# A change to a kernel

A Trainium2 kernel in Tile for eight cores. Each change is traced through the code before it is run; then its result is given, and at the end why.

## The inputs

From the reference program:

~~~python
kernel_name = 'mk_seq_preln_d1_jaxref_r8_7ce3b1'
~~~

The reference program's inputs, by name, type and shape, before any split over the cores:

~~~text
L0_attn_x: bfloat16 [4, 1024, 128]
L0_attn_Wqkv: bfloat16 [128, 384]
L0_attn_Wout: bfloat16 [128, 128]
L0_ffn_group_centroids: bfloat16 [8, 128]
L0_ffn_expert_centroids: bfloat16 [32, 128]
L0_ffn_bias: bfloat16 [32]
L0_ffn_wg: bfloat16 [32, 128, 256]
L0_ffn_wu: bfloat16 [32, 128, 256]
L0_ffn_wd: bfloat16 [32, 256, 128]
L0_ffn_sg: bfloat16 [128, 256]
L0_ffn_su: bfloat16 [128, 256]
L0_ffn_sd: bfloat16 [256, 128]
~~~

## The kernel

This version passes the check below. Parts that the changes do not touch are left out, as marked.

~~~python
import numpy as np
import ml_dtypes
import concourse.bass as bass
from concourse import mybir
BF = mybir.dt.bfloat16
F32 = mybir.dt.float32
OP = mybir.AluOpType
AF = mybir.ActivationFunctionType
ET = mybir.EngineType
AX = mybir.AxisListType.X
NC = 8
NJ = 8
H, HD = 16, 8
E, G, K = 32, 8, 4
CAP = 640
EPS = 1e-5
LN2 = float(np.log(2.0))
SAFE = (60.0 * 8 ** 0.5 / 128) ** 2
DBG = None
def input_shard_spec():
    return {}
def _bf(a):
    return np.ascontiguousarray(a).astype(ml_dtypes.bfloat16)
def _tables():
# ... lines 25 to 27 left out
    w = np.arange(128)[None, None, None, :]
    pos = (par * 8 + c) * 64 - 64 + w
    ang = pos * (10000.0 ** (-(p % 4) / 4.0))
    cos, sin = np.cos(ang), np.sin(ang)
    sc = 1.0 / np.sqrt(8.0)
    q = np.arange(64)[None, None, None, :]
    mask = ((p <= q + 64) & (p >= q + 1)) & ((par * 8 + c > 0) | (p >= 64))
    percore = np.concatenate([
        (cos[..., 64:] * sc).reshape(NC, 128, 128), (sin[..., 64:] * sc).reshape(NC, 128, 128),
        cos.reshape(NC, 128, 256), sin.reshape(NC, 128, 256),
        np.broadcast_to(mask, (NC, 128, 2, 64)).reshape(NC, 128, 128)], axis=2)
    i128 = np.arange(128)
    blk = 4 * (np.arange(4)[:, None] // 2) + i128[None, :] // 32
    jj = np.arange(NJ)[None, :, None, None]
    rr = np.arange(NC)[None, None, :, None]
    cc = np.arange(NC)[:, None, None, None]
    mt = ((8 * jj + rr) < (8 * blk.reshape(1, 1, 1, 512) + cc)) & (rr != cc)
    mt = mt.reshape(NC, NJ, NC * 512)
    tri = (i128[:, None] < i128[None, :])
    trii = (i128[:, None] <= i128[None, :])
    bsel = (blk.T[:, :, None] == np.arange(8)[None, None, :])
    iotat = np.broadcast_to(np.arange(512)[None, :] - 256, (128, 512))
    big = 128 * np.eye(128)
    full, wide, half = (np.concatenate([np.arange(k) - 128, np.arange(128 - k) - 128]) for k in (128, 96, 64))
    iotas = np.broadcast_to(np.concatenate([full] * 4 + [wide] * 4 + [half] * 4)[None, :], (128, 1536))
    caps = np.broadcast_to(np.concatenate([np.full(n, k - 128.5) for n, k in ((12, 128), (6, 96), (8, 64), (6, 32))])[None, :],
                           (128, 32))
    tokc = np.broadcast_to((np.arange(4)[None, :, None] * 128 + i128[:, None, None] - 256), (128, 4, 32)).reshape(128, 128)
    glob = np.concatenate([tri, trii, np.ones((128, 128)), bsel.reshape(128, 32), iotat, tokc, tri - big, trii,
                           tri, tri - big, iotas], axis=1)
    hm = ((i128[:, None] // 8) % 4 == np.arange(4)[None, :])
    e32 = np.arange(32)
    f32 = np.concatenate([np.eye(128), hm, np.ones((128, 1)), np.broadcast_to(-e32[None, :], (128, 32)), -(i128 % 32)[:, None],
                          np.broadcast_to(e32[None, :], (128, 32)), caps], axis=1).astype(np.float32)
    maskq = np.where(mask.transpose(0, 2, 3, 1), 0.0, -1e30)
    maskq = np.concatenate([maskq, maskq], axis=2).transpose(0, 2, 1, 3).reshape(NC, 128, 256)
    return _bf(maskq), _bf(percore), _bf(mt), _bf(glob), _bf(np.concatenate([np.eye(128), i128[:, None] % 64 == np.arange(64)[None, :],
                                                                 np.ones((128, 1)), i128[:, None] // 8 == i128[None, :] // 8, (i128 % 32)[:, None]], axis=1)), f32
def kernel(tc, ins, outs):
    nc = tc.nc
    maskq_d, percore_d, mt_d, glob_d, id_d, f32_d = [nc.inline_tensor(a, name=n) for a, n in zip(
        _tables(), ("t_maskq", "t_percore", "t_mt", "t_glob", "t_id", "t_f32"))]
    def dbg(name, ap, dt):
        if DBG is None:
            return
        t = nc.dram_tensor("dbg_" + name, list(ap.shape), dt)
        nc.sync.dma_start(out=t[tuple(slice(None) for _ in ap.shape)], in_=ap)
        DBG[name] = "dbg_" + name
    pid = nc.partition_id()
    x = ins["L0_attn_x"][:, :, :].rearrange("b t d -> (b t) d")
    out = outs[0][:, :, :].rearrange("b t d -> (b t) d")
    with tc.sbuf_pool(name="const", bufs=1) as cst, tc.sbuf_pool(name="keep", bufs=1) as keep, \
            tc.sbuf_pool(name="work", bufs=1) as wk, tc.psum_pool(name="ps", bufs=1) as ps:
        def bank(tag, bufs=2, dt=F32):
            return ps.tile([128, 512 if dt == F32 else 1024], dt, name="b" + tag, tag=tag, bufs=bufs)
        xw = keep.tile([128, NJ, 128], BF, name="xw")
        xo = keep.tile([128, 4, 128], BF, name="xo")
        xb = x.rearrange("(j n) d -> n j d", n=512)
        xh = x[448:4032, :].rearrange("(j n) d -> n j d", n=512)
        xz = x[0:1024, :]
        own = bass.ds(pid * 64, 64)
        nc.sync.dma_start(out=xw[64:128, :, :], in_=xb[own, :, :])
        nc.scalar.dma_start(out=xw[0:64, 1:8, :], in_=xh[own, :, :])
        nc.scalar.dma_start(out=xw[0:64, 0, :], in_=xz[bass.ds(((pid + 7) % 8) * 64, 64), :])
        ident_t = cst.tile([128, 322], BF, name="ident_t")
        nc.sync.dma_start(out=ident_t[:], in_=id_d[:, :])
        wqkv = cst.tile([128, 384], BF, name="wqkv")
        nc.sync.dma_start(out=wqkv[:], in_=ins["L0_attn_Wqkv"][:, :])
        pc = cst.tile([128, 896], BF, name="pc")
        nc.scalar.dma_start(out=pc[:], in_=percore_d[bass.ds(pid, 1), :, :].rearrange("o p f -> (o p) f"))
        f32t = cst.tile([128, 230], F32, name="f32t")
        nc.sync.dma_start(out=f32t[:], in_=f32_d[:, :])
        wout = cst.tile([128, 128], BF, name="wout")
        nc.sync.dma_start(out=wout[:], in_=ins["L0_attn_Wout"][:, :])
        xo4 = x.rearrange("(a s n) d -> s n a d", s=4, n=512)
        for s in range(4):
            nc.sync.dma_start(out=xo[s * 32:s * 32 + 32, :, :].rearrange("u (a b) d -> u a (b d)", b=2),
                              in_=xo4[s, own, :, :].rearrange("(u b) a d -> u a b d", b=2))
        cent = cst.tile([40, 128], BF, name="cent")
        nc.sync.dma_start(out=cent[0:32, :], in_=ins["L0_ffn_expert_centroids"][:, :])
        nc.sync.dma_start(out=cent[32:40, :], in_=ins["L0_ffn_group_centroids"][:, :])
        biasb = cst.tile([128, 32], BF, name="biasb")
        nc.sync.dma_start(out=biasb[:], in_=ins["L0_ffn_bias"][:].unsqueeze(0).broadcast_to([128, 32]))
        glob = cst.tile([128, 3104], BF, name="glob")
        nc.sync.dma_start(out=glob[:], in_=glob_d[:, :])
        mt = cst.tile([8, 8, 512], BF, name="mt")
        nc.sync.dma_start(out=mt[:].rearrange("p r f -> p (r f)"),
                          in_=mt_d[bass.ds(pid, 1), :, :].rearrange("o p f -> (o p) f"))
        sgu = cst.tile([128, 2, 256], BF, name="sgu")
        nc.sync.dma_start(out=sgu[:, 0, :], in_=ins["L0_ffn_sg"][:, :])
        nc.sync.dma_start(out=sgu[:, 1, :], in_=ins["L0_ffn_su"][:, :])
        sdw = cst.tile([128, 2, 128], BF, name="sdw")
        nc.sync.dma_start(out=sdw[:], in_=ins["L0_ffn_sd"][:, :].rearrange("(c p) d -> p c d", p=128))
        wall = cst.tile([128, E, 768], BF, name="wall")
        for q in range(8):
            es_ = slice(4 * q, 4 * q + 4)
            nc.sync.dma_start(out=wall[:, es_, 0:256], in_=ins["L0_ffn_wg"][es_, :, :].rearrange("e p h -> p e h"))
            nc.sync.dma_start(out=wall[:, es_, 256:512], in_=ins["L0_ffn_wu"][es_, :, :].rearrange("e p h -> p e h"))
            nc.sync.dma_start(out=wall[:, es_, 512:768].rearrange("p e (c d) -> p e c d", c=2),
                              in_=ins["L0_ffn_wd"][es_, :, :].rearrange("e (p c) d -> p e c d", c=2))
        tri, trii, ones = glob[:, 0:128], glob[:, 128:256], glob[:, 256:384]
        bsel = glob[:, 384:416].rearrange("p (i j) -> p i j", j=8)
        iotat = glob[:, 416:928]
# ... lines 131 to 138 left out
        bb = cst.tile([128, 2], F32, name="bb")
        nc.vector.memset(bb[:, 0:1], 20.0 * LN2)
        nc.vector.memset(bb[:, 1:2], EPS)
        warmt = cst.tile([128, 512], BF, name="warmt")
        nc.vector.memset(warmt[:].bitcast(F32), 0.0)
        vp = keep.tile([128, NJ, 8, 17], BF, name="vp")
        nc.gpsimd.memset(vp[:], 1.0)
        onz = keep.tile([128, NJ, 8, 2, 8], BF, name="onz")
        nc.gpsimd.memset(onz[:].rearrange("p j h t d -> p (j h t d)").bitcast(F32), 0.0)
        wrot = cst.tile([128, 256], BF, name="wrot")
        wv = wqkv[:, 0:256].rearrange("p (h two f) -> p h two f", two=2, f=4)
        wr = wrot[:].rearrange("p (h two f) -> p h two f", two=2, f=4)
        nc.gpsimd.tensor_scalar(out=wr[:, :, 0, :], in0=wv[:, :, 1, :], scalar1=-1.0, scalar2=0.0, op0=OP.mult, op1=OP.add)
        nc.gpsimd.tensor_copy(out=wr[:, :, 1, :], in_=wv[:, :, 0, :])
        cT = keep.tile([128, 40], F32, name="cT")
        x1 = keep.tile([128, 4, 128], F32, name="x1")
        xf = keep.tile([128, 4, 128], F32, name="xf")
        xfb = keep.tile([128, 4, 128], BF, name="xfb")
        xT = keep.tile([128, 512], BF, name="xT")
        tg = keep.tile([128, 4, 32, 2], BF, name="tg")
        tgu = keep.tile([128, 4, 32, 2], BF, name="tgu")
        hmz = keep.tile([128, 4], F32, name="hmz")
        fl = keep.tile([128, 4], F32, name="fl")
        c2 = keep.tile([128, 2], BF, name="c2")
        def warm(n):
            for _ in range(n):
                nc.tensor.matmul(bank("c")[:], warmt[:, 0:128], warmt[:], start=True, stop=True)
        def fill(n):
            w = bank("acc", 1)
            for _ in range(n):
                nc.tensor.matmul(w[:], warmt[:, 0:128], warmt[:], start=True, stop=True)
        def guard():
            wsq = wk.tile([128, 256], BF, name="wsq")
            nc.gpsimd.tensor_tensor(out=wsq[:], in0=wqkv[:, 0:256], in1=wqkv[:, 0:256], op=OP.mult)
            cs = bank("a")
            for n in range(2):
                nc.tensor.matmul(cs[:, n:n + 1], wsq[:, n * 128:n * 128 + 128], ident_t[:, 192:193], start=True, stop=True)
            nc.scalar.copy(out=c2[:], in_=cs[:, 0:2])
            return cs
        def guard2(cs):
            nc.tensor.matmul(cs[:, 2:4], ident_t[:, 193:321], c2[:], start=True, stop=True)
            nc.vector.tensor_copy(out=fl[:, 0:2], in_=cs[:, 2:4])
        def guard3():
            nc.vector.tensor_tensor(out=fl[:, 1:2], in0=fl[:, 0:1], in1=fl[:, 1:2], op=OP.mult)
            nc.vector.tensor_scalar(out=fl[:, 3:4], in0=fl[:, 1:2], scalar1=SAFE, scalar2=None, op0=OP.is_le)
            nc.vector.tensor_scalar(out=hmz[:], in0=hm, scalar1=fl[:, 3:4], scalar2=None, op0=OP.mult)
            nc.vector.tensor_scalar(out=fl[:, 0:1], in0=fl[:, 3:4], scalar1=-1.0, scalar2=1.0, op0=OP.mult, op1=OP.add)
        cn = keep.tile([40, 128], F32, name="cn")
        def centroids():
            csq = wk.tile([40, 128], F32, name="csq")
            cs = wk.tile([40, 4], F32, name="cs")
            nc.scalar.activation(csq[:], cent[:], AF.Square, accum_out=cs[:, 0:1])
            nc.vector.tensor_scalar(out=cs[:, 1:2], in0=cs[:, 0:1], scalar1=1e-24, scalar2=2.0 ** 40, op0=OP.max, op1=OP.mult)
            nc.scalar.activation(cs[:, 2:3], cs[:, 1:2], AF.Ln)
            nc.scalar.activation(cs[:, 3:4], cs[:, 2:3], AF.Exp, bias=bb[0:40, 0:1], scale=-0.5)
            nc.vector.tensor_scalar(out=cn[:], in0=cent[:], scalar1=cs[:, 3:4], scalar2=None, op0=OP.mult)
        def centroids2():
            ctp = bank("c")
            nc.tensor.transpose(ctp[:, 0:40], cn[:], identf[0:40, 0:40])
            nc.scalar.copy(out=cT[:], in_=ctp[:, 0:40])
        KT = keep.tile([128, NJ, 128], BF, name="KT")
        def queries():
            return wk.tile([128, NJ, 4, 64], BF, name="Qbd", tag="qbd", bufs=1)
        Qbd = [queries()]
        def probs():
            return wk.tile([128, NJ, H, 64], BF, name="P", tag="big", bufs=1)
        P = [probs()]
        def rope(dst, a, b, cos, sin, nb, n, eng):
            f = nb * n
            t1 = wk.tile([128, 512], BF, name="rt1", tag="rt1", bufs=3)
            t2 = wk.tile([128, 512], BF, name="rt2", tag="rt2", bufs=3)
            v3 = lambda t: t[:, 0:f].rearrange("p (b n) -> p b n", b=nb)
            bc = lambda t: t.unsqueeze(1).broadcast_to([128, nb, n])
            nc.vector.tensor_tensor(out=v3(t1), in0=v3(a), in1=bc(cos), op=OP.mult)
            nc.vector.tensor_tensor(out=v3(t2), in0=v3(b), in1=bc(sin), op=OP.mult)
            eng.tensor_tensor(out=dst, in0=t1[:, 0:f], in1=t2[:, 0:f], op=OP.add)
        class Half:
            def __init__(self, hf):
                self.hf = hf
                self.js = slice(hf * 4, hf * 4 + 4)
                self.st = wk.tile([128, 4, 6], F32, name="st", tag="st", bufs=2)
                self.mv = wk.tile([128, 4, 2], F32, name="mv", tag="mv", bufs=2)
                self.rs = wk.tile([128, 3, 4], F32, name="rs", tag="rs", bufs=2)
            def stats(self, lo, hi):
                for jj in range(lo, hi):
                    nc.vector.bn_stats(out=self.st[:, jj, :], in_=xw[:, self.hf * 4 + jj, :])
            def aggr(self):
                for jj in range(4):
                    nc.vector.bn_aggr(out=self.mv[:, jj, :], in_=self.st[:, jj, :])
            def rstd(self):
                nc.scalar.activation(self.rs[:, 0, :], self.mv[:, :, 1], AF.Ln, bias=bb[:, 1:2])
                nc.scalar.activation(self.rs[:, 1, :], self.rs[:, 0, :], AF.Exp, scale=-0.5)
            def shift(self):
                nc.vector.scalar_tensor_tensor(out=self.rs[:, 2, :], in0=self.mv[:, :, 0], scalar=-1.0, in1=self.rs[:, 1, :],
                                               op0=OP.mult, op1=OP.mult)
            def norm(self, pool):
                xn = wk.tile([128, 4, 128], BF, name="xn", tag="xn", bufs=2)
                tp = ps.tile([128, 1024], BF, name="tp", tag="acc", bufs=1)
# ... lines 237 to 244 left out
                self.xnT = wk.tile([128, 4, 128], BF, name="xnT", tag="xnT", bufs=2)
                nc.scalar.copy(out=self.xnT[:].rearrange("p j w -> p (j w)"), in_=tp[:, 0:512])
            def projq(self):
                qq = ps.tile([128, 512], F32, name="qq", tag="d", bufs=1)
                self.qa, self.qb = qq[:, 0:256], qq[:, 256:512]
                nc.tensor.matmul(self.qa[:, 0:256], wqkv[:, 0:128], self.xnT[:, :, 64:128], start=True, stop=True)
                nc.tensor.matmul(self.qb[:, 0:256], wrot[:, 0:128], self.xnT[:, :, 64:128], start=True, stop=True)
            def projk(self):
                self.ka, self.kb = bank("c"), bank("c")
                xall = self.xnT[:].rearrange("p j w -> p (j w)")
                nc.tensor.matmul(self.ka[:], wqkv[:, 128:256], xall, start=True, stop=True)
                nc.tensor.matmul(self.kb[:], wrot[:, 128:256], xall, start=True, stop=True)
            def projv(self):
                self.vb = ps.tile([128, 512], F32, name="vb", tag="b", bufs=2) if self.hf == 0 else \
                    ps.tile([128, 512], F32, name="vb", tag="acc", bufs=1)
                for jj in range(4):
                    nc.tensor.matmul(self.vb[:, jj * 128:jj * 128 + 128], self.xnT[:, jj, :], wqkv[:, 256:384], start=True, stop=True)
            def copyv(self):
                nc.scalar.copy(out=vp[:, self.js, :, 0:16], in_=self.vb[:].rearrange("p (j h c) -> p j h c", j=4, c=16))
            def ropeq(self):
                self.QT = wk.tile([128, 4, 64], BF, name="QT", tag="QT", bufs=2)
                rope(self.QT[:].rearrange("p j w -> p (j w)"), self.qa, self.qb, cosQ, sinQ, 2, 128, nc.vector)
            def split(self, hm, nscalar):
                for hh in range(4):
                    if hh < nscalar:
                        nc.scalar.activation(Qbd[0][:, self.js, hh, :], self.QT[:], AF.Copy, scale=hm[:, hh:hh + 1])
                    else:
                        nc.vector.tensor_scalar(out=Qbd[0][:, self.js, hh, :], in0=self.QT[:], scalar1=hm[:, hh:hh + 1], scalar2=None,
                                                op0=OP.mult)
            def ropek(self):
                rope(KT[:, self.js, :].rearrange("p j w -> p (j w)"), self.ka, self.kb, cosK, sinK, 2, 256, nc.vector)
# ... lines 276 to 289 left out
        def scores(ch, gs=range(4)):
            j = 2 * ch
            for g in gs:
                sT = bank("ab"[g % 2])
                for jj in range(2):
                    nc.tensor.matmul(sT[:, jj * 256:jj * 256 + 256], KT[g * 32:g * 32 + 32, j + jj, :],
                                     Qbd[0][g * 32:g * 32 + 32, j + jj, :, :].rearrange("p h q -> p (h q)"), start=True, stop=True)
                nc.scalar.activation(P[0][:, j:j + 2, g * 4:g * 4 + 4, :].rearrange("p j h q -> p j (h q)"),
                                     sT[:].rearrange("p (j f) -> p j f", j=2), AF.Exp)
                if (ch, g) in pooled:
                    mask(ch, g, nc.gpsimd)
        def mask(ch, g, eng):
            pv = P[0][:, 2 * ch:2 * ch + 2, g * 4:g * 4 + 4, :]
            eng.tensor_tensor(out=pv, in0=pv, in1=msk[:].unsqueeze(2).broadcast_to([128, 2, 4, 64]), op=OP.mult)
        def scores_max(ch):
            mq = wk.tile([128, 2, 128], BF, name="mq")
# ... lines 306 to 308 left out
            for j in (2 * ch, 2 * ch + 1):
                for g in range(4):
# ... lines 311 to 315 left out
                    sm_ = wk.tile([128, 2, 128], F32, name="sm_", tag="sm_", bufs=2)
                    nc.vector.tensor_tensor(out=sm_[:], in0=sq[:, 0:256].rearrange("p (h k) -> p h k", h=2),
                                            in1=mqs[-1][:, j % 2, :].unsqueeze(1).broadcast_to([128, 2, 128]), op=OP.add)
                    mx = wk.tile([128, 4, 2], F32, name="mx", tag="mx", bufs=2)
# ... lines 320 to 325 left out
                    pq = wk.tile([128, 2, 128], BF, name="pq", tag="pq", bufs=2)
# ... lines 327 to 332 left out
        def values(ch):
            oc = ps.tile([128, 2, 8, 17], F32, name="oc", tag="d", bufs=1)
# ... lines 335 to 339 left out
            rd = wk.tile([128, 2, 8], F32, name="rd", tag="rd", bufs=2)
# ... lines 341 to 345 left out
        def project_out(hf, act=False, gap=lambda: None):
# ... lines 347 to 350 left out
            aT = wk.tile([128, 256], BF, name="aT", tag="aT", bufs=2)
# ... lines 352 to 359 left out
        sm = keep.tile([128, 8, 4], F32, name="sm")
        es = keep.tile([128, 4, 32], F32, name="es")
        em = keep.tile([128, 4, 32], F32, name="em")
        t8 = keep.tile([128, 4, 8], F32, name="t8")
        used = keep.tile([128, 4, 32], BF, name="used")
        class Choice:
            def __init__(self, hf):
                self.hf = hf
                self.a = slice(hf * 2, hf * 2 + 2)
                self.mv = wk.tile([128, 2, 2], F32, name="mv2", tag="mv2", bufs=2)
                self.xfT = wk.tile([128, 256], F32, name="xfT", tag="xfT", bufs=2)
            def stats(self):
                st = wk.tile([128, 2, 6], F32, name="st2", tag="st2", bufs=2)
                for ii in range(2):
                    nc.vector.bn_stats(out=st[:, ii, :], in_=x1[:, self.hf * 2 + ii, :])
                for ii in range(2):
                    nc.vector.bn_aggr(out=self.mv[:, ii, :], in_=st[:, ii, :])
            def rstd(self):
                nc.scalar.activation(sm[:, 0, self.a], self.mv[:, :, 1], AF.Ln, bias=bb[:, 1:2])
                nc.scalar.activation(sm[:, 1, self.a], sm[:, 0, self.a], AF.Exp, scale=-0.5)
            def norm(self):
                xtp = bank("c")
                for ii in range(2):
                    i = self.hf * 2 + ii
                    nc.vector.tensor_scalar(out=xf[:, i, :], in0=x1[:, i, :], scalar1=self.mv[:, ii, 0:1], scalar2=sm[:, 1, i:i + 1],
                                            op0=OP.subtract, op1=OP.mult)
                    nc.tensor.transpose(xtp[:, ii * 128:ii * 128 + 128], xf[:, i, :], identf)
                nc.scalar.copy(out=self.xfT[:], in_=xtp[:, 0:256])
                nc.gpsimd.tensor_copy(out=xfb[:, self.a, :], in_=xf[:, self.a, :])
                nc.gpsimd.tensor_copy(out=xT[:, self.hf * 256:self.hf * 256 + 256], in_=self.xfT[:])
            def length(self):
                a = self.a
                nc.vector.tensor_tensor(out=sm[:, 2, a], in0=sm[:, 1, a], in1=sm[:, 1, a], op=OP.mult)
                nc.vector.scalar_tensor_tensor(out=sm[:, 3, a], in0=sm[:, 2, a], scalar=128.0, in1=self.mv[:, :, 1],
                                               op0=OP.mult, op1=OP.mult)
                nc.vector.tensor_scalar(out=sm[:, 4, a], in0=sm[:, 3, a], scalar1=1e-24, scalar2=2.0 ** 40, op0=OP.max, op1=OP.mult)
                nc.scalar.activation(sm[:, 5, a], sm[:, 4, a], AF.Ln)
                nc.scalar.activation(sm[:, 6, a], sm[:, 5, a], AF.Exp, bias=bb[:, 0:1], scale=-0.5)
            def score(self):
                self.sc = ps.tile([128, 2, 40], F32, name="sc", tag="b", bufs=2)
                for ii in range(2):
                    nc.tensor.matmul(self.sc[:, ii, :], self.xfT[:, ii * 128:ii * 128 + 128], cT[:], start=True, stop=True)
            def pick(self):
                hf, a, sc = self.hf, self.a, self.sc
                g8 = wk.tile([128, 2, 8], F32, name="g8", tag="g8", bufs=2)
# ... lines 405 to 408 left out
                lt = wk.tile([128, 2, 8], F32, name="lt", tag="lt", bufs=2)
# ... lines 410 to 414 left out
        def top4(hf):
            a = slice(2 * hf, 2 * hf + 2)
            for i in (2 * hf, 2 * hf + 1):
                nc.vector.max(out=t8[:, i, :], in_=em[:, i, :])
            nc.vector.tensor_tensor(out=used[:, a, :], in0=em[:, a, :], in1=t8[:, a, 3:4].broadcast_to([128, 2, 32]), op=OP.is_ge)
        def choose(hf):
            c = Choice(hf)
            c.stats()
            c.rstd()
            c.norm()
            c.length()
            c.score()
            c.pick()
        pos = keep.tile([128, 4, 32], BF, name="pos")
        gate = keep.tile([128, 4, 32], F32, name="gate")
        gr = keep.tile([128, 4, 32], F32, name="gr")
        posf = keep.tile([128, 4, 32], F32, name="posf")
        def rank():
            cnt_ps = ps.tile([8, 32], F32, name="cnt_ps", tag="b", bufs=2)
            for i in range(4):
                nc.tensor.matmul(cnt_ps[:], bsel[:, i, :], used[:, i, :], start=(i == 0), stop=(i == 3))
            cmine = wk.tile([8, 32], BF, name="cmine")
            call = wk.tile([8, 8, 32], BF, name="call")
            nc.vector.tensor_copy(out=cmine[:], in_=cnt_ps[:])
            with tc.collective(replica_groups=[list(range(8))], shared_outs=[call[:]], sems=1) as cc:
                inc = cc.remote_dma_broadcast_einops(call[:], cmine[:], remote_sem=cc.sems[0], repeat="R p f -> S p R f")
                cc.wait_inc(cc.sems[0], inc if isinstance(inc, int) else 16, acquire=[call[:]])
            lr = ps.tile([128, 4, 32], F32, name="lr", tag="a", bufs=2)
            for i in range(4):
# ... lines 444 to 448 left out
            dd = wk.tile([128, 4, 32], F32, name="dd")
            gs = wk.tile([128, 2, 4], F32, name="gs")
            nc.vector.tensor_tensor(out=dd[:], in0=em[:], in1=t8[:, :, 0:1].broadcast_to([128, 4, 32]), op=OP.subtract)
            nc.scalar.activation(dd[:], dd[:], AF.Exp)
            nc.vector.tensor_tensor(out=dd[:], in0=dd[:], in1=used[:], op=OP.mult)
            nc.vector.tensor_reduce(out=gs[:, 0, :], in_=dd[:], op=OP.add, axis=AX)
            nc.vector.reciprocal(out=gs[:, 1, :], in_=gs[:, 0, :])
            nc.vector.tensor_tensor(out=gate[:], in0=dd[:], in1=gs[:, 1, :].unsqueeze(2).broadcast_to([128, 4, 32]), op=OP.mult)
            of = ps.tile([128, 4, 32], F32, name="of", tag="b", bufs=2)
            for i in range(4):
                for r in range(8):
                    nc.tensor.matmul(of[:, i, :], mt[:, r, i * 128:i * 128 + 128], call[:, r, :], start=(r == 0), stop=(r == 7))
            nc.vector.tensor_copy(out=gr[:], in_=lr[:])
            nc.vector.tensor_tensor(out=gr[:], in0=gr[:], in1=of[:], op=OP.add)
            nc.vector.scalar_tensor_tensor(out=tgu[:, :, :, 1], in0=gr[:], scalar=float(CAP), in1=gate[:], op0=OP.is_lt, op1=OP.mult)
        TILES = [(r, None, 128) for r in range(12)] + [(r, r + 14, 96) for r in range(12, 18)] + \
                [(r, r + 4, 64) for r in range(18, 22)]
        TILES_ALL = TILES + [(e, None, 128) for e in range(E)]
        wsort = []
        perm = keep.tile([32, 32], BF, name="perm")
        rk = keep.tile([32, 100], F32, name="rk")
        lrs = keep.tile([128, 4, 32], F32, name="lrs")
        posT = keep.tile([32, 512], BF, name="posT")
        kgT = keep.tile([32, 512], BF, name="kgT")
        cmine = keep.tile([8, 32], BF, name="cmine0")
        call = keep.tile([8, 8, 32], BF, name="call0")
        ddg = keep.tile([128, 4, 32], F32, name="ddg")
        order = keep.tile([1, 32], mybir.dt.int32, name="order")
        def first_ranks():
            pT = bank("a")
            one2 = ones.unsqueeze(1).broadcast_to([128, 2, 128])
            nc.tensor.matmul(pT[0:32, 0:256], used[:, 0, :], trib[:, 0:256], start=True, stop=False)
            nc.tensor.matmul(pT[0:32, 0:256], used[:, 1, :], trib[:, 256:512], start=False, stop=True)
            nc.tensor.matmul(pT[0:32, 256:512], used[:, 0, :], one2, start=True, stop=False)
            nc.tensor.matmul(pT[0:32, 256:512], used[:, 1, :], one2, start=False, stop=False)
            nc.scalar.copy(out=posT[:, 0:256], in_=pT[0:32, 0:256])
            return pT
        def sort(dt, pT):
            nc.vector.tensor_tensor(out=ddg[:], in0=em[:], in1=t8[:, :, 0:1].broadcast_to([128, 4, 32]), op=OP.subtract)
            gexp = nc.scalar.activation(ddg[:], ddg[:], AF.Exp)
            nc.gpsimd.tensor_tensor(out=ddg[:], in0=ddg[:], in1=used[:], op=OP.mult)
            for i in range(4):
                nc.tensor.matmul(dt[0:32, 32:64], ones[:, 0:32], used[:, i, :], start=(i == 0), stop=(i == 3))
            for i in range(4):
                nc.tensor.matmul(dt[0:32, 64:65], used[:, i, :], ones[:, 0:1], start=(i == 0), stop=(i == 3))
            nc.vector.scalar_tensor_tensor(out=rk[:, 0:33], in0=dt[0:32, 32:65], scalar=32.0, in1=rowtab[0:32, :], op0=OP.mult, op1=OP.add)
            nc.tensor.matmul(pT[0:32, 256:512], used[:, 2, :], trib[:, 0:256], start=False, stop=False)
            nc.tensor.matmul(pT[0:32, 256:512], used[:, 3, :], trib[:, 256:512], start=False, stop=True)
# ... lines 497 to 499 left out
            nc.vector.tensor_scalar(out=rk[:, 64:96], in0=rk[:, 0:32], scalar1=rk[:, 32:33], scalar2=None, op0=OP.is_gt,
                                    op1=OP.add, accum_out=rk[:, 99:100])
            nc.vector.tensor_scalar(out=perm[:], in0=iota32[0:32, :], scalar1=rk[:, 99:100], scalar2=None, op0=OP.is_equal)
            nc.vector.tensor_copy(out=cmine[:], in_=dt[0:8, 0:32])
            nc.tensor.matmul(dt[0:1, 96:128], ident_t[0:32, 321:322], perm[:], start=True, stop=True)
# ... lines 505 to 507 left out
            gs = wk.tile([128, 2, 4], F32, name="gs")
            nc.vector.tensor_reduce(out=gs[:, 0, :], in_=ddg[:], op=OP.add, axis=AX)
            nc.vector.tensor_copy(out=order[:], in_=dt[0:1, 96:128])
            nc.vector.tensor_copy(out=pos[:].rearrange("p i e -> p (i e)"), in_=dt[:, 128:256])
            nc.vector.reciprocal(out=gs[:, 1, :], in_=gs[:, 0, :])
            return gexp, lr, gs
        def exchange():
            with tc.collective(replica_groups=[list(range(8))], shared_outs=[call[:]], sems=1) as cc:
                cc.remote_dma_broadcast_einops(call[:], cmine[:], remote_sem=cc.sems[0], repeat="R p f -> S p R f")
                cc.wait_inc(cc.sems[0], 16, acquire=[call[:]])
        def local():
            lr = ps.tile([128, 4, 32], F32, name="lr", tag="a", bufs=2)
            for i in range(4):
                a, b = i // 2, i % 2
                terms = [(ones, k) for k in range(2 * a)] + [(trii if b else tri, 2 * a), (tri, 2 * a + 1)]
                for n, (m, k) in enumerate(terms):
                    nc.tensor.matmul(lr[:, i, :], m, used[:, k, :], start=(n == 0), stop=(n == len(terms) - 1))
            return lr
        def load_sorted():
            regs = {}
            big = wk.tile([128, 10, 768], BF, name="wbig", tag="big", bufs=1)
            for t, (ra, rb, cap) in enumerate(TILES):
                if t < 10:
                    wsort.append(big[:, t:t + 1, :])
                elif rb is None:
                    wsort.append(wk.tile([128, 1, 768], BF, name="ws", tag="ws", bufs=2)[:])
                elif t == 12:
                    wsort.append(wk.tile([128, 2, 768], BF, name="wq", tag="qbd", bufs=1)[:])
                else:
                    wsort.append(wk.tile([128, 2, 768], BF, name="ws2", tag="ws2", bufs=8)[:])
                for n, r in enumerate((ra, rb)):
                    if r is not None:
                        if r not in regs:
                            c8 = r // 8 * 8
                            _, v = nc.values_load_multi_w_load_instructions(
                                order[0:1, c8:c8 + 8], engines=[ET.SP], min_val=0, max_val=31,
                                skip_runtime_bounds_check_because="a permutation of 0..31")
                            regs.update(zip(range(c8, c8 + 8), v))
                        e = regs[r]
                        nc.sync.dma_start(out=wsort[t][:, n, :], in_=wall[:, bass.ds(e, 1), :].rearrange("p o f -> p (o f)"))
        def kept(dt, between):
            of = dt[:, 256:384]
            for i in range(4):
                for r in range(8):
                    nc.tensor.matmul(of[:, i * 32:i * 32 + 32], mt[:, r, i * 128:i * 128 + 128], call[:, r, :], start=(r == 0), stop=(r == 7))
            kg = wk.tile([128, 4, 32], BF, name="kg")
            nc.vector.tensor_tensor(out=gr[:].rearrange("p i e -> p (i e)"), in0=lrs[:].rearrange("p i e -> p (i e)"), in1=of, op=OP.add)
            nc.vector.scalar_tensor_tensor(out=kg[:], in0=gr[:], scalar=float(CAP), in1=gate[:], op0=OP.is_lt, op1=OP.mult)
            between()
            kT = ps.tile([32, 1024], BF, name="kT", tag="a", bufs=2)
            for i in range(4):
                nc.tensor.transpose(kT[:, i * 128:i * 128 + 128], kg[:, i, :], ident)
            nc.scalar.copy(out=kgT[:], in_=kT[:, 0:512])
        def kept2(dt):
            for i in range(4):
                nc.tensor.matmul(dt[:, 384 + i * 32:416 + i * 32], kgT[:, i * 128:i * 128 + 128], perm[:], start=True, stop=True)
            nc.vector.tensor_copy(out=tg[:, :, :, 1], in_=dt[:, 384:512].rearrange("p (i e) -> p i e", e=32))
        fin = keep.tile([128, 4, 128], BF, name="fin")
        hT = keep.tile([128, 2, 512], BF, name="hT")
        def shared_up(c, tag="c"):
            gp, up = bank("b"), bank(tag, 1 if tag == "acc" else 2)
            nc.tensor.matmul(gp[:], sgu[:, 0, c * 128:c * 128 + 128], xT[:], start=True, stop=True)
            nc.tensor.matmul(up[:], sgu[:, 1, c * 128:c * 128 + 128], xT[:], start=True, stop=True)
            return gp, up
        def shared_act(gp):
            sl = wk.tile([128, 512], BF, name="sl", tag="sl", bufs=3)
            nc.scalar.activation(sl[:], gp[:], AF.Silu)
            return sl
        def shared_mul(c, sl, up):
            nc.vector.tensor_tensor(out=hT[:, c, :], in0=up[:], in1=sl[:], op=OP.mult)
        def shared_down(acc):
            first = True
            for i in range(4):
                for c in range(2):
                    nc.tensor.matmul(acc[:, i, :], hT[:, c, i * 128:i * 128 + 128], sdw[:, c, :], start=first, stop=False,
                                     skip_group_check=True)
                    first = False
        def shared(acc):
            for c in range(2):
                gp, up = shared_up(c)
                shared_mul(c, shared_act(gp), up)
            shared_down(acc)
        class Experts:
            def __init__(self, acc, pos, tg, tiles, weights, base, pt):
                self.acc, self.pos, self.tg, self.tiles, self.base, self.pt = acc, pos, tg, tiles, base, pt
                self.weights = weights
                self.oh, self.pe, self.xg, self.h, self.oe, self.pts, self.ot = {}, {}, {}, {}, {}, {}, {}
            def runs(self, q):
                out = []
                for n, t in enumerate(self.tiles[q]):
                    ra, rb, cap = TILES_ALL[t]
                    for lo, hi, r in ((0, cap, ra),) + (((cap, 128, rb),) if rb is not None else ()):
                        for o in out:
                            if o[0] == lo and o[1] == hi and o[2] + o[3] == n and o[4] + o[3] == r:
                                o[3] += 1
                                break
                        else:
                            out.append([lo, hi, n, 1, r])
                return out
            def onehot(self, q, direct=(), chunks=range(4)):
                n = len(self.tiles[q])
                b0 = self.base[q]
                io = iotas[:, b0 * 128:(b0 + n) * 128]
                if 0 in chunks:
                    self.oh[q] = wk.tile([128, 4, 4, 128], BF, name="oh", tag="oh", bufs=3)
                    self.pe[q] = wk.tile([128, 4, 4, 128], BF, name="pe_", tag="pe_", bufs=2)
                pe_, oh = self.pe[q], self.oh[q]
                for i in direct:
                    for lo, hi, t, m, r in self.runs(q):
                        nc.vector.tensor_tensor(out=oh[:, i, t:t + m, lo:hi], in0=io.rearrange("p (t s) -> p t s", s=128)[:, t:t + m, lo:hi],
                                                in1=self.pos[:, i, r:r + m].unsqueeze(2).broadcast_to([128, m, hi - lo]), op=OP.is_equal)
                rest = [i for i in chunks if i not in direct]
                for i in rest:
                    if q < 2:
                        span = slice(i, i + 1)
                    elif i % 2 == 0:
                        span = slice(i, i + 2)
                    else:
                        span = None
                    for lo, hi, t, m, r in self.runs(q) if span else ():
                        nc.gpsimd.tensor_copy(
                            out=pe_[:, span, t:t + m, lo:hi],
                            in_=self.pos[:, span, r:r + m].unsqueeze(3).broadcast_to([128, span.stop - span.start, m, hi - lo]))
                    nc.vector.tensor_tensor(out=oh[:, i, 0:n, :].rearrange("p e s -> p (e s)"), in0=io,
                                            in1=pe_[:, i, 0:n, :].rearrange("p e s -> p (e s)"), op=OP.is_equal)
            def gather(self, q):
                n = len(self.tiles[q])
                xg_ps = bank("a")
                for k, i in enumerate((0, 3, 1, 2) if q == 0 else range(4)):
                    nc.tensor.matmul(xg_ps[:, 0:n * 128], xfb[:, i, :], self.oh[q][:, i, 0:n, :].rearrange("p e s -> p (e s)"),
                                     start=(k == 0), stop=(k == 3))
                xg = wk.tile([128, 4, 128], BF, name="xg", tag="xgs", bufs=2)
                nc.scalar.copy(out=xg[:, 0:n, :].rearrange("p e s -> p (e s)"), in_=xg_ps[:, 0:n * 128])
                self.xg[q] = xg
            def points(self, q):
                n = len(self.tiles[q])
                for k, t in enumerate(self.tiles[q]):
                    ra, rb, cap = TILES_ALL[t]
                    w = 2 if rb is None else 4
                    for i in range(4):
                        g = self.tg[:, i, ra, :] if rb is None else self.tg[:, i, ra:rb + 1:rb - ra, :]
                        nc.tensor.matmul(self.pt[:, t * 4:t * 4 + w], self.oh[q][:, i, k, :], g, start=(i == 0), stop=(i == 3))
                pts = wk.tile([128, 4, 2], F32, name="pts", tag="pts", bufs=3)
                for lo, hi, t, m, r in self.runs(q):
                    c = 0 if lo == 0 else 2
                    t0 = self.tiles[q][0] + t
                    nc.vector.tensor_copy(out=pts[lo:hi, t:t + m, :],
                                          in_=self.pt[lo:hi, t0 * 4:(t0 + m) * 4].rearrange("p (t c) -> p t c", c=4)[:, :, c:c + 2])
                self.pts[q] = pts
            def gateup(self, q, pairs=(0, 2)):
                n = len(self.tiles[q])
                xg = self.xg[q]
                if 0 in pairs:
                    self.h[q] = wk.tile([128, 4, 2, 128], BF, name="h", tag="h", bufs=2)
                h = self.h[q]
                for e2 in pairs:
# ... lines 664 to 666 left out
                    for w, ps_ in ((0, gp), (1, up)):
                        for ee in range(min(2, n - e2)):
                            t = self.tiles[q][e2 + ee]
                            ra, rb, cap = TILES_ALL[t]
                            for part, lo, hi in ((0, 0, cap),) + (((1, cap, 128),) if rb is not None else ()):
                                wv = self.weights(t, part)[:, w * 256:w * 256 + 256].rearrange("p (h c) -> p c h", c=2)
                                for c in range(2):
                                    o = (ee * 2 + c) * 128
                                    nc.tensor.matmul(ps_[:, o + lo:o + hi], wv[:, c, :], xg[:, e2 + ee, lo:hi], start=True, stop=True)
                    m = min(2, n - e2)
                    sl = wk.tile([128, 512], BF, name="sl", tag="sl", bufs=3)
                    nc.scalar.activation(sl[:, 0:m * 256], gp[:, 0:m * 256], AF.Silu)
                    nc.vector.tensor_tensor(out=h[:, e2:e2 + m, :, :].rearrange("p e c s -> p (e c s)"), in0=up[:, 0:m * 256],
                                            in1=sl[:, 0:m * 256], op=OP.mult)
            def down(self, q):
                tl = self.tiles[q]
                oe = wk.tile([128, 4, 128], BF, name="oe", tag="oe", bufs=2)
                k = 0
                while k < len(tl):
                    two = TILES_ALL[tl[k]][1] is not None
                    grp = [tl[k]]
                    while len(grp) < (2 if two else 4) and k + len(grp) < len(tl) and TILES_ALL[tl[k + len(grp)]][2] == TILES_ALL[tl[k]][2]:
                        grp.append(tl[k + len(grp)])
                    ob = bank("a")
                    wd_ = 256 if two else 128
                    for n, t in enumerate(grp):
                        for c in range(2):
                            if two:
                                w = self.weights(t, None)[:, :, 512 + c * 128:640 + c * 128]
                            else:
                                w = self.weights(t, 0)[:, 512 + c * 128:640 + c * 128]
                            nc.tensor.matmul(ob[:, n * wd_:n * wd_ + wd_], self.h[q][:, k + n, c, :], w, start=(c == 0), stop=(c == 1))
                    m = len(grp)
                    cap = TILES_ALL[tl[k]][2]
                    if two:
                        ov = ob[:, 0:m * 256].rearrange("p (t two d) -> p t two d", two=2, d=128)
                        nc.scalar.copy(out=oe[0:cap, k:k + m, :], in_=ov[0:cap, :, 0, :])
                        nc.scalar.copy(out=oe[cap:128, k:k + m, :], in_=ov[cap:128, :, 1, :])
                    else:
                        nc.scalar.copy(out=oe[:, k:k + m, :], in_=ob[:, 0:m * 128].rearrange("p (t d) -> p t d", d=128))
                    k += m
                self.oe[q] = oe
            def backhot(self, q):
                for e in range(len(self.tiles[q])):
                    ot = wk.tile([128, 512], BF, name="ot", tag=("rt1", "rt2", "xn", "xnT")[e], bufs=(3, 3, 2, 2)[e])
                    nc.vector.tensor_scalar(out=ot[:], in0=iotat, scalar1=self.pts[q][:, e, 0:1], scalar2=self.pts[q][:, e, 1:2],
                                      op0=OP.is_equal, op1=OP.mult)
                    self.ot[q, e] = ot
            def scatter(self, q, last):
                n = len(self.tiles[q])
                for ih in range(2):
                    for e in range(n):
                        for i in (2 * ih, 2 * ih + 1):
                            nc.tensor.matmul(self.acc[:, i, :], self.ot[q, e][:, i * 128:i * 128 + 128], self.oe[q][:, e, :], start=False,
                                             stop=(last and e == n - 1), skip_group_check=True)
            def loop(self, last, early=False, after=lambda: None):
                nq = len(self.tiles)
                for q in range(nq):
                    if q > 0 or not early:
                        self.gateup(q)
                    self.points(q)
                    self.backhot(q)
                    if q == 0:
                        after()
                    if q + 1 < nq and (q > 0 or not early):
                        self.gather(q + 1)
                    if q + 2 < nq:
                        self.onehot(q + 2)
                    if q > 0:
                        self.scatter(q - 1, False)
                    self.down(q)
                self.scatter(nq - 1, last)
        def alarm(dt):
            ov = wk.tile([128, 4, 32], F32, name="ov")
            nc.vector.tensor_tensor(out=ov[:], in0=pos[:], in1=caps.unsqueeze(1).broadcast_to([128, 4, 32]), op=OP.is_gt)
            nc.vector.tensor_tensor(out=ov[:], in0=ov[:], in1=tg[:, :, :, 1], op=OP.mult)
            nc.vector.tensor_reduce(out=fl[:, 1:2], in_=ov[:].rearrange("p i e -> p (i e)"), op=OP.max, axis=AX)
            nc.vector.scalar_tensor_tensor(out=fl[:, 2:3], in0=fl[:, 1:2], scalar=0.0, in1=fl[:, 0:1], op0=OP.is_gt, op1=OP.add)
            fp = dt[0:1, 88:89]
            nc.tensor.matmul(fp, fl[:, 2:3], f32t[:, 132:133], start=True, stop=True)
            fm = wk.tile([1, 8], F32, name="fm")
            fall = wk.tile([1, 8, 8], F32, name="fall")
            nc.gpsimd.memset(fm[:], 0.0)
            nc.vector.tensor_copy(out=fm[:, 0:1], in_=fp)
            with tc.collective(replica_groups=[list(range(8))], shared_outs=[fall[:]], sems=1) as cc:
                cc.remote_dma_broadcast_einops(fall[:], fm[:], remote_sem=cc.sems[0], repeat="R p f -> S p R f")
                cc.wait_inc(cc.sems[0], 16, acquire=[fall[:]])
            fs = wk.tile([1, 2], F32, name="fs")
            fi = wk.tile([1, 1], mybir.dt.int32, name="fi")
            nc.vector.tensor_reduce(out=fs[:, 0:1], in_=fall[:].rearrange("p r f -> p (r f)"), op=OP.add, axis=AX)
            nc.vector.tensor_scalar(out=fi[:], in0=fs[:, 0:1], scalar1=0.0, scalar2=None, op0=OP.is_gt)
            return nc.values_load(fi[0:1, 0:1], min_val=0, max_val=1)
        def finish(acc):
            for a in range(2):
                sl = slice(2 * a, 2 * a + 2)
                nc.vector.tensor_tensor(out=fin[:, sl, :], in0=acc[:, sl, :], in1=x1[:, sl, :], op=OP.add)
        every_ = [keep.tile([128, 8, 256], BF, name=f"every{a}") for a in range(2)]
        def store():
            ov = out.rearrange("(a s r u b) d -> a s u r (b d)", a=2, s=4, r=8, b=2)
            every = every_
            with tc.collective(replica_groups=[list(range(8))], shared_outs=[e[:] for e in every], sems=2) as cc:
                for a in range(2):
                    cc.remote_dma_broadcast_einops(every[a][:], fin[:, 2 * a:2 * a + 2, :].rearrange("p b d -> p (b d)"),
                                                   remote_sem=cc.sems[a], repeat="R p f -> S p R f")
                for a in range(2):
                    cc.wait_inc(cc.sems[a], 16, acquire=[every[a][:]])
            for a in range(2):
                for s in range(4):
                    eng = (nc.sync, nc.scalar)[s % 2]
                    eng.dma_start(out=ov[a, s, :, :, :], in_=every[a][s * 32:s * 32 + 32, :, :])
        h0, h1 = Half(0), Half(1)
        ch0, ch1 = Choice(0), Choice(1)
        groups = [list(range(max(4 * q - 2, 0), 4 * q + 2)) for q in range(6)]
        acc = None
        with tc.manual_schedule(engines={ET.DVE, ET.Activation, ET.PE, ET.Pool}):
            warm(13)
# ... lines 783 to 825 left out
            centroids2()
            nc.gpsimd.tensor_copy(out=tg[:, :, :, 0], in_=tokc)
            mask(3, 2, nc.vector)
            mask(3, 3, nc.vector)
# ... lines 830 to 843 left out
            top4(0)
            up0 = shared_up(0, "acc")
            pT = first_ranks()
            warm(1)
            ch1.pick()
            top4(1)
            dt = ps.tile([128, 512], F32, name="dt", tag="d", bufs=1)
# ... lines 851 to 853 left out
            load_sorted()
            nc.gpsimd.tensor_tensor(out=gate[:], in0=ddg[:], in1=gs[:, 1, :].unsqueeze(2).broadcast_to([128, 4, 32]), op=OP.mult)
            ex = Experts(None, pos, tg, groups, lambda t, p: wsort[t][:, p, :] if p is not None else wsort[t], [0, 0, 0, 2, 4, 8], dt)
            sl0, sl1 = shared_act(up0[0]), shared_act(up1[0])
            ex.onehot(0, (0, 3))
            nc.vector.tensor_copy(out=lrs[:], in_=lr[:])
            ex.gather(0)
            shared_mul(0, sl0, up0[1])
            acc = ps.tile([128, 4, 128], F32, name="acc", tag="acc", bufs=1)
            ex.acc = acc
            ex.onehot(1, (), (0, 1))
            kept(dt, lambda: (ex.onehot(1, (), (2, 3)), ex.gateup(0)))
            ex.gather(1)
            kept2(dt)
            shared_mul(1, sl1, up1[1])
            shared_down(acc)
        with tc.issue_after(gexp.ins):
            unsafe = []
            ex.loop(True, True, lambda: unsafe.append(alarm(dt)))
        finish(acc)
        store()
        with tc.If(unsafe[0] > 0):
            P[0] = probs()
            Qbd[0] = queries()
            for hf in range(2):
                project(hf, hm)
                for ch in (2 * hf, 2 * hf + 1):
                    scores_max(ch)
                    values(ch)
                project_out(hf)
                choose(hf)
                top4(hf)
            rank()
            nc.gpsimd.tensor_copy(out=tgu[:, :, :, 0], in_=tokc)
            dt = ps.tile([128, 512], F32, name="dt", tag="d", bufs=1)
            acc = ps.tile([128, 4, 128], F32, name="acc", tag="acc", bufs=1)
            shared(acc)
            for n in range(4):
                posn = wk.tile([128, 4, 32], BF, name="posn", tag="posn", bufs=2)
                nc.vector.tensor_scalar(out=posn[:], in0=posf[:], scalar1=-128.0 * n - 129, scalar2=None, op0=OP.add)
                ex = Experts(acc, posn, tgu, [list(range(22 + 4 * q, 26 + 4 * q)) for q in range(8)],
                             lambda t, p: wall[:, t - 22, :], [0] * 8, dt[:, 0:512])
                ex.onehot(0)
                ex.onehot(1)
                ex.gather(0)
                ex.loop(n == 3)
            finish(acc)
            store()
~~~

## The check

Each version is built for the chip and then run in the instruction-level simulator with its race detector on. The run must end, and the outputs must be finite and agree with the reference within bounds. A version can fail by a data race, a semaphore race, a deadlock, NaN or inf, wrong values, a read of memory that it has not written, or a refusal by the build. The simulator fills memory that was never written with NaN and refuses most reads of bytes that still belong to an earlier tile. Tile gives a tile its slot at its first write; tiles of one tag take their slots in the order in which the code first writes them, while other ready work may be reordered; a deadlock over slots is found when the kernel is built.

## Change 1, to the kernel above

~~~diff
--- before.py
+++ after.py
@@ -617,11 +617,16 @@
                         nc.vector.tensor_tensor(out=oh[:, i, t:t + m, lo:hi], in0=io.rearrange("p (t s) -> p t s", s=128)[:, t:t + m, lo:hi],
                                                 in1=self.pos[:, i, r:r + m].unsqueeze(2).broadcast_to([128, m, hi - lo]), op=OP.is_equal)
                 rest = [i for i in chunks if i not in direct]
+                if q >= 2:
+                    rest = [0, 1, 2]
+                    for lo, hi, t, m, r in self.runs(q):
+                        nc.gpsimd.tensor_tensor(out=oh[:, 3, t:t + m, lo:hi], in0=io.rearrange("p (t s) -> p t s", s=128)[:, t:t + m, lo:hi],
+                                                in1=self.pos[:, 3, r:r + m].unsqueeze(2).broadcast_to([128, m, hi - lo]), op=OP.is_equal)
                 for i in rest:
                     if q < 2:
                         span = slice(i, i + 1)
                     elif i % 2 == 0:
-                        span = slice(i, i + 2)
+                        span = slice(i, min(i + 2, 3))
                     else:
                         span = None
                     for lo, hi, t, m, r in self.runs(q) if span else ():
~~~

### Trace

1. The diff has one hunk, in `Experts.onehot`. For `q >= 2` it sets `rest = [0, 1, 2]`, and for chunk 3 it issues `nc.gpsimd.tensor_tensor(out=oh[:, 3, t:t + m, lo:hi], ... op=OP.is_equal)` per run. The span for even `i` becomes `slice(i, min(i + 2, 3))`. Buffers touched: `oh` (tag "oh", bufs 3), `pe_` (tag "pe_", bufs 2), `iotas` (in `glob`), `self.pos`. No PSUM, semaphore or new tag.

2. Which calls reach it? In the main path, `onehot(0, (0, 3))`, `onehot(1, (), (0, 1))` and `onehot(1, (), (2, 3))` have q < 2, so they are unchanged. `loop` calls `self.onehot(q + 2)` with default `chunks=range(4)` and `direct=()`, for q+2 = 2..5 (six groups), and 2..7 in the `If` branch. So `rest` was [0,1,2,3] and is now [0,1,2]; nothing a caller asked for is dropped.

3. Spans by hand: i=0 gives `slice(0, 2)`; i=1 gives None; i=2 gives `slice(2, min(4, 3))` = `slice(2, 3)`, width 1. The copy's broadcast uses `span.stop - span.start` = 1, which matches `pe_[:, 2:3, ...]`. The vector compare for i = 0, 1, 2 reads `pe_[:, i, 0:n, :]`, all written. `pe_[:, 3]` is no longer written; does anything read it? Only that compare reads `pe_`, and i=3 has left `rest`. No unwritten read there.

4. Does the new write cover `oh[:, 3, 0:n, :]`? groups: q=0 [0,1], q=1 [0..5] from max(2,0)=2: [2..5], q=2 [6..9], q=3 [10..13], q=4 [14..17], q=5 [18..21]. For q=2, four tiles cap 128: one run (0,128,t=0,m=4,r=6). For q=3, tiles 10, 11 cap 128, then 12, 13 with (ra 12, rb 26, cap 96). Runs: [0,128,0,2,10], [0,96,2,2,12], [96,128,2,2,26]. Tile 13's rb=27 joins the third: n=3 = 2+1, r=27 = 26+1. Coverage is complete. For q=5: [0,64,0,4,18] and [64,128,0,4,22]. Complete. The fallback branch uses tiles 22..., whose TILES_ALL entry is (e, None, 128), one run of 4. `gather` and `points` read columns 0:n only.

5. Shapes: `io` is `[128, n*128]`; rearranged with s=128 and sliced `[:, t:t+m, lo:hi]` it is [128, m, hi-lo]. in1 is `self.pos[:, 3, r:r+m].unsqueeze(2).broadcast_to([128, m, hi-lo])`, the same. out `oh[:, 3, t:t+m, lo:hi]`, the same. These are the patterns of the `direct` vector branch. Base indices [.., 2, 4, 8] with n=4 select iota tiles 2..5 (full, then wide at 4): q=3 base is 2, giving full, full, wide, wide; q=4 base 4 wide; q=5 base 8 half. Right.

6. Is the operand legal on Pool? All three operands are SBUF: `oh`, `glob` and `pos`/`posn` are from SBUF pools, so the PSUM ban is not met. The kernel already uses gpsimd `tensor_tensor` with mult, including a broadcast in1 (`gate`, `mask`). The question is `is_equal` on Pool. The Trainium skill lists elementwise work on GPSIMD as slower and names no restriction on compare operators; it does not say outright that is_equal is accepted. TENSOR_TENSOR is dispatched in software on the cores, and fp32 compute is the ordinary elementwise path. A refusal remains possible but no printed line shows one.

7. Values: BF integers within -256..511 or so on the main path; pos as bf16 is the same operand that `pe_` copied as bf16. Equality gives 1.0 or 0.0 in bf16, exact, as on Vector. Pool reading stale bytes from another core's partitions? Each instruction reads partition p and writes partition p, and `pos` comes from Vector, awaited across engines.

8. Slots and order: the first write of the new `oh` tile is now the Pool instruction, ahead of the `pe_` copy. Manual schedule covers the main path's early part; the `loop` is outside it. With tag "oh" bufs 3, `oh[q+2]` takes the slot of `oh[q-1]`. Its last readers are `gather(q-1)` and `points(q-1)`, issued in iteration q-1, before `onehot(q+2)` in iteration q. So Pool waits on PE, and PE's earlier work depends on nothing later on Pool. In the first trip q=0, `oh[2]` takes a fresh third slot. `pe_[2]` reuses `pe_[0]`, whose readers are Vector compares for chunks 1, 2 already issued. Could Pool block ahead of something PE needs? Pool's intervening `fm` memset, in `alarm` during q=0, precedes `onehot(2)`. No cycle appears.

9. Vector and Pool write different chunks of one `oh` tile: chunk 3 against 0..2, disjoint bytes. `gather` reads all four, and Tile orders it after both engines. Two Vector inputs in one instruction still start at partition 0. SBUF footprint is unchanged.

10. The riskiest new access is the Pool write to `oh[:, 3, ...]`; the full cover by `self.runs(q)` and Tile's dependency into `gather` close it. What is left is whether the builder takes `is_equal` on Pool. The forecast is a pass, with build refusal as the main alternative.

Verdict before the run: it passes the check (chance of passing: 77 in 100).

### Result

The version was refused by the build.

~~~text
AssertionError: tensor_tensor on nc.gpsimd: is_equal with in0 dt.bfloat16, in1 dt.bfloat16 and out dt.bfloat16 has no Pool-engine datapath: with a floating-point out the Pool engine runs only pow, or add, subtract and mult on floating-point inputs (neuron-cc: NCC_IBIR766 "the Pool engine only supports pow/add/subtract/mult for float TensorTensor", or NCC_IXCG966 / NCC_IXCG083 when in0 is a 32- or 64-bit integer); use nc.vector.tensor_tensor
~~~

## Trying a fix

The message refuses a Pool `tensor_tensor` whose operator is `is_equal` with bfloat16 `in0`, `in1` and `out`: for a floating-point output Pool takes only pow, or add, subtract and mult on floating-point inputs. The line is the added `nc.gpsimd.tensor_tensor` on `oh[:, 3, ...]`, where `io`, `self.pos` and `oh` are all `BF`. Steps 6 and 10 left the question open. The other printed Pool `tensor_tensor` calls use mult or add's family, none a comparison. A repair that keeps chunk 3's work on Pool must give Pool an allowed operator and still produce 1.0 or 0.0. Pool can form `io` minus `pos` for chunk 3, without `pe_`, and Vector can compare that difference with 0.0 in place. Moving the line to `nc.vector`, as the message suggests, would take chunk 3's work off Pool.

~~~diff
--- before.py
+++ after.py
@@ -622,5 +622,5 @@
                     for lo, hi, t, m, r in self.runs(q):
                         nc.gpsimd.tensor_tensor(out=oh[:, 3, t:t + m, lo:hi], in0=io.rearrange("p (t s) -> p t s", s=128)[:, t:t + m, lo:hi],
-                                                in1=self.pos[:, 3, r:r + m].unsqueeze(2).broadcast_to([128, m, hi - lo]), op=OP.is_equal)
+                                                in1=self.pos[:, 3, r:r + m].unsqueeze(2).broadcast_to([128, m, hi - lo]), op=OP.subtract)
                 for i in rest:
                     if q < 2:
@@ -636,4 +636,8 @@
                     nc.vector.tensor_tensor(out=oh[:, i, 0:n, :].rearrange("p e s -> p (e s)"), in0=io,
                                             in1=pe_[:, i, 0:n, :].rearrange("p e s -> p (e s)"), op=OP.is_equal)
+                if q >= 2:
+                    nc.vector.tensor_scalar(out=oh[:, 3, 0:n, :].rearrange("p e s -> p (e s)"),
+                                            in0=oh[:, 3, 0:n, :].rearrange("p e s -> p (e s)"),
+                                            scalar1=0.0, scalar2=None, op0=OP.is_equal)
             def gather(self, q):
                 n = len(self.tiles[q])
~~~

Subtract on bfloat16 is among the forms the message allows. The difference of two integers is zero only when they are equal, and rounding a nonzero integer to bfloat16 never gives zero, so the mask stays exact. The runs cover all n tiles before Vector reads them. The new risk is Vector's wait on Pool at chunk 3; Pool waits only for the slot's earlier readers, `gather` and `points` of group q-1, so no cycle is visible. No space is added. Chance of passing: 88 in 100.

The patched version passed the check.

The run confirms that the build takes Pool's `subtract` and that the compare with 0.0 gives values within bounds, though not on a chip. The patch cures the fault. It gives up a Pool-only chunk 3: Vector now finishes it.

The cause's "use mult or add's family" is loose: the other printed Pool `tensor_tensor` calls all name `OP.mult`. "Pool waits only for the slot's earlier readers" is false: its subtract also depends on the writes of its inputs, which are Vector's write of `pos` or `posn` and the load of the iota table.

## Why change 1 failed

The rule comes from the message: the engine, the operator and the dtypes decide, and a float compare is outside what Pool's `tensor_tensor` runs. Shapes, coverage of the runs and slot order play no part. Before the change, Pool's only work in `onehot` was to expand `pos` into `pe_` with `tensor_copy`, and `nc.vector` made every printed `is_equal` compare, so nothing asked Pool for one.

On a chip. The build refuses this version, so no program exists and nothing reaches a chip.

The trace in hindsight. Step 6 went wrong. It asked the right question, whether Pool accepts `is_equal`, and kept a refusal possible, but leaned to a pass with nothing shown that licensed the compare.

The printed code gave a warning, though no proof: every `gpsimd.tensor_tensor` shown outside the change uses `OP.mult`, while every `is_equal` `tensor_tensor` runs on `nc.vector`. The precedents that step 6 cited were all mult, so they said nothing of a compare.

Step 8 puts `gather(q-1)` in iteration q-1, which is false: `loop` issues it in iteration q-2, or it is issued before the loop. `points(q-1)` does belong to iteration q-1. Both still come before `onehot(q + 2)`, so the conclusion about the slot stands, and the patched version, whose Pool subtract writes that slot first, passed. Step 7's "-256..511 or so" is a loose bound for `iotas`, which holds only -128 to -1, and its "exact, as on Vector" supposes a Pool compare that the build does not accept.

To carry over. When a change moves a floating-point `tensor_tensor` from Vector to Pool, check its operator against pow, add, subtract and mult; a Pool mult elsewhere in the kernel does not license a compare.
